# Attention tail of the decoder layer: key-before-query projection and rotation, separate PSUM banks for the last pair's output, and a reordered TensorE schedule at the cross-attention/self-attention seam

A Trainium2 kernel in raw Bass, reviewed for correctness before it was run.

## The reference

~~~python
import numpy as np
import jax
import jax.numpy as jnp
def _softmax(x, axis=-1):
    return jax.nn.softmax(x, axis=axis)
def _gelu(x):
    return jax.nn.gelu(x, approximate=True)
def _silu(x):
    return jax.nn.silu(x)
def _sigmoid(x):
    return jax.nn.sigmoid(x)
def _layernorm(x, axis=-1, eps=1e-05):
    m = jnp.mean(x, axis=axis, keepdims=True)
    v = jnp.var(x, axis=axis, keepdims=True)
    return (x - m) / jnp.sqrt(v + eps)
def _scatter_add(tgt, idx, src, axis=0):
    return tgt.at[idx].add(src)
def _segment_sum(src, seg, n):
    return jax.ops.segment_sum(src, seg, n)
kernel_name = 'mk_xattn_ffn_d1_seqx_r8_f9c058'
def setup_inputs(seed: int=0):
    np.random.seed(seed)
    _w = jnp.asarray
    def _rec_inputs():
        import jax
        import jax.numpy as jnp
        _rk = jax.random.key(seed)
        x = -0.0002928 + 1 * jax.random.normal(jax.random.fold_in(_rk, 1), (16, 56, 128), jnp.float32)
        _lenS = 56 - jax.random.randint(jax.random.fold_in(_rk, 7), (16,), 0, max(1, 56 // 4) + 1, jnp.int32)
        _lenS2 = 1500 - jax.random.randint(jax.random.fold_in(_rk, 8), (16,), 0, max(1, 1500 // 4) + 1, jnp.int32)
        _ctx_1024P = jax.random.normal(jax.random.fold_in(_rk, 11), (16, 16, 128), jnp.float32)
        _ctx_1024c = jax.random.dirichlet(jax.random.fold_in(_rk, 511), 0.3 * jnp.ones((16,), jnp.float32), (16, 1500))
        _ctx_1024t = jnp.einsum('bsk,bkd->bsd', _ctx_1024c, _ctx_1024P)
        _ctx_1024t = _ctx_1024t * jax.lax.rsqrt(jnp.mean(jnp.square(_ctx_1024t)) + 1e-12) * 0.953939
        ctx_1024 = -1.39393e-06 + 0.999914 * (_ctx_1024t + 0.3 * jax.random.normal(jax.random.fold_in(_rk, 611), (16, 1500, 128), jnp.float32))
        _validS = jnp.arange(56)[None, :] < _lenS[:, None]
        _validS2 = jnp.arange(1500)[None, :] < _lenS2[:, None]
        _causal = jnp.tril(jnp.ones((56, 56), dtype=bool))
        mask_BxSxS2_bf1 = jnp.ones((16, 56, 1500), dtype=bool)
        return (x, ctx_1024, mask_BxSxS2_bf1)
    x, ctx_1024, mask_BxSxS2_bf1 = _rec_inputs()
    def _L0_xattn_setup():
        import jax, jax.numpy as jnp
        import numpy as np
        B, S, D = (2, 256, 128)
        H, DQK, DV, DOUT = (16, 64, 64, 128)
        key = jax.random.key(seed)
        ks = jax.random.split(key, 8)
        query = jax.random.normal(ks[0], (B, S, D), dtype=jnp.float32)
        k_in = jax.random.normal(ks[1], (B, S, D), dtype=jnp.float32)
        value = jax.random.normal(ks[2], (B, S, D), dtype=jnp.float32)
        mask = jnp.ones((B, S, S), dtype=bool)
        Wq = jax.random.normal(ks[3], (H, D, DQK), dtype=jnp.float32) * np.sqrt(2.0 / (D + DQK))
        Wk = jax.random.normal(ks[4], (H, D, DQK), dtype=jnp.float32) * np.sqrt(2.0 / (D + DQK))
        Wv = jax.random.normal(ks[5], (H, D, DV), dtype=jnp.float32) * np.sqrt(2.0 / (D + DV))
        Wo = jax.random.normal(ks[6], (H * DV, DOUT), dtype=jnp.float32) * np.sqrt(2.0 / (H * DV + DOUT))
        return {'query': query, 'key': k_in, 'value': value, 'mask': mask, 'Wq': Wq, 'Wk': Wk, 'Wv': Wv, 'Wo': Wo}
    _L0_xattn_all = _L0_xattn_setup()
    _L0_xattn_in = {k: v for k, v in _L0_xattn_all.items() if k in ('Wq', 'Wk', 'Wv', 'Wo')}
    del _L0_xattn_all
    def _L0_ffn_setup():
        import jax, jax.numpy as jnp
        import numpy as np
        D = 128
        H = 16
        KV = 8
        HD = D // H
        M = 448
        E = 8
        TOPK = 2
        EPS = 1e-06
        ROPE_THETA = 10000.0
        def _rmsnorm(x, w, eps=EPS):
            xf = x.astype(jnp.float32)
            var = jnp.mean(xf * xf, axis=-1, keepdims=True)
            return (xf * jax.lax.rsqrt(var + eps)).astype(x.dtype) * w
        def _rope(q, k):
            S = q.shape[1]
            inv_freq = 1.0 / ROPE_THETA ** (jnp.arange(0, HD, 2, dtype=jnp.float32) / HD)
            ang = jnp.arange(S, dtype=jnp.float32)[:, None] * inv_freq[None, :]
            cos = jnp.concatenate([jnp.cos(ang), jnp.cos(ang)], axis=-1)[None, :, None, :]
            sin = jnp.concatenate([jnp.sin(ang), jnp.sin(ang)], axis=-1)[None, :, None, :]
            def rot_half(t):
                t1, t2 = jnp.split(t, 2, axis=-1)
                return jnp.concatenate([-t2, t1], axis=-1)
            return (q * cos + rot_half(q) * sin, k * cos + rot_half(k) * sin)
        key = jax.random.key(seed)
        ks = jax.random.split(key, 12)
        s = 0.02
        B, S = (2, 128)
        return {'x': jax.random.normal(ks[0], (B, S, D), jnp.float32), 'ln1_w': jnp.ones((D,), jnp.float32), 'ln2_w': jnp.ones((D,), jnp.float32), 'wq': jax.random.normal(ks[1], (D, H * HD), jnp.float32) * s, 'wk': jax.random.normal(ks[2], (D, KV * HD), jnp.float32) * s, 'wv': jax.random.normal(ks[3], (D, KV * HD), jnp.float32) * s, 'wo': jax.random.normal(ks[4], (H * HD, D), jnp.float32) * s, 'router_w': jax.random.normal(ks[5], (D, E), jnp.float32) * s, 'w_gate': jax.random.normal(ks[6], (E, D, M), jnp.float32) * s, 'w_up': jax.random.normal(ks[7], (E, D, M), jnp.float32) * s, 'w_down': jax.random.normal(ks[8], (E, M, D), jnp.float32) * s}
    _L0_ffn_all = _L0_ffn_setup()
    _L0_ffn_in = {k: v for k, v in _L0_ffn_all.items() if k in ('ln1_w', 'ln2_w', 'wq', 'wk', 'wv', 'wo', 'router_w', 'w_gate', 'w_up', 'w_down')}
    del _L0_ffn_all
    return {'x': x, 'ctx_1024': ctx_1024, 'mask_BxSxS2_bf1': mask_BxSxS2_bf1, 'L0_xattn_Wq': _L0_xattn_in['Wq'], 'L0_xattn_Wk': _L0_xattn_in['Wk'], 'L0_xattn_Wv': _L0_xattn_in['Wv'], 'L0_xattn_Wo': _L0_xattn_in['Wo'], 'L0_ffn_ln1_w': _L0_ffn_in['ln1_w'], 'L0_ffn_ln2_w': _L0_ffn_in['ln2_w'], 'L0_ffn_wq': _L0_ffn_in['wq'], 'L0_ffn_wk': _L0_ffn_in['wk'], 'L0_ffn_wv': _L0_ffn_in['wv'], 'L0_ffn_wo': _L0_ffn_in['wo'], 'L0_ffn_router_w': _L0_ffn_in['router_w'], 'L0_ffn_w_gate': _L0_ffn_in['w_gate'], 'L0_ffn_w_up': _L0_ffn_in['w_up'], 'L0_ffn_w_down': _L0_ffn_in['w_down']}
def reference(x, ctx_1024, mask_BxSxS2_bf1, L0_xattn_Wq, L0_xattn_Wk, L0_xattn_Wv, L0_xattn_Wo, L0_ffn_ln1_w, L0_ffn_ln2_w, L0_ffn_wq, L0_ffn_wk, L0_ffn_wv, L0_ffn_wo, L0_ffn_router_w, L0_ffn_w_gate, L0_ffn_w_up, L0_ffn_w_down):
    import jax
    import jax.numpy as jnp
    def _L0_xattn_ref(query, key, value, mask, Wq, Wk, Wv, Wo):
        import jax, jax.numpy as jnp
        import numpy as np
        B, S, D = (2, 256, 128)
        H, DQK, DV, DOUT = (16, 64, 64, 128)
        n_seq = query.shape[-2]
        q = jnp.einsum('...i,hio->...ho', query, Wq)
        k = jnp.einsum('...i,hio->...ho', key, Wk)
        v = jnp.einsum('...i,hio->...ho', value, Wv)
        scale = 1.0 / np.sqrt(n_seq).astype(np.float32)
        logits = jnp.einsum('...ihj,...khj->...hik', q, k) * scale
        neg_inf = jnp.where(mask, jnp.float32(0.0), -jnp.inf)
        logits = logits + neg_inf[..., None, :, :]
        probs = jax.nn.softmax(logits, axis=-1)
        out = jnp.einsum('...hij,...jhk->...ihk', probs, v)
        out = out.reshape(out.shape[:-2] + (H * DV,))
        return out @ Wo
    def _L0_ffn_ref(x, ln1_w, ln2_w, wq, wk, wv, wo, router_w, w_gate, w_up, w_down):
        import jax, jax.numpy as jnp
        import numpy as np
        D = 128
        H = 16
        KV = 8
        HD = D // H
        M = 448
        E = 8
        TOPK = 2
        EPS = 1e-06
        ROPE_THETA = 10000.0
        def _rmsnorm(x, w, eps=EPS):
            xf = x.astype(jnp.float32)
            var = jnp.mean(xf * xf, axis=-1, keepdims=True)
            return (xf * jax.lax.rsqrt(var + eps)).astype(x.dtype) * w
        def _rope(q, k):
            S = q.shape[1]
            inv_freq = 1.0 / ROPE_THETA ** (jnp.arange(0, HD, 2, dtype=jnp.float32) / HD)
            ang = jnp.arange(S, dtype=jnp.float32)[:, None] * inv_freq[None, :]
            cos = jnp.concatenate([jnp.cos(ang), jnp.cos(ang)], axis=-1)[None, :, None, :]
            sin = jnp.concatenate([jnp.sin(ang), jnp.sin(ang)], axis=-1)[None, :, None, :]
            def rot_half(t):
                t1, t2 = jnp.split(t, 2, axis=-1)
                return jnp.concatenate([-t2, t1], axis=-1)
            return (q * cos + rot_half(q) * sin, k * cos + rot_half(k) * sin)
        B, S, _ = x.shape
        h = _rmsnorm(x, ln1_w)
        q = (h @ wq).reshape(B, S, H, HD)
        k = (h @ wk).reshape(B, S, KV, HD)
        v = (h @ wv).reshape(B, S, KV, HD)
        q, k = _rope(q, k)
        rep = H // KV
        k = jnp.repeat(k, rep, axis=2)
        v = jnp.repeat(v, rep, axis=2)
        scores = jnp.einsum('bqhd,bkhd->bhqk', q, k) / jnp.sqrt(jnp.float32(HD))
        causal = jnp.tril(jnp.ones((S, S), bool))
        scores = jnp.where(causal[None, None], scores, jnp.finfo(scores.dtype).min)
        attn = jax.nn.softmax(scores, axis=-1)
        ao = jnp.einsum('bhqk,bkhd->bqhd', attn, v).reshape(B, S, H * HD)
        x = x + ao @ wo
        h = _rmsnorm(x, ln2_w)
        logits = h @ router_w
        probs = jax.nn.softmax(logits, axis=-1)
        topv, topi = jax.lax.top_k(probs, TOPK)
        topv = topv / jnp.sum(topv, axis=-1, keepdims=True)
        weights = jnp.sum(jax.nn.one_hot(topi, E, dtype=h.dtype) * topv[..., None], axis=-2)
        gate = jnp.einsum('bsd,edm->bsem', h, w_gate)
        up = jnp.einsum('bsd,edm->bsem', h, w_up)
        act = jax.nn.silu(gate) * up * weights[..., None]
        moe = jnp.einsum('bsem,emd->bsd', act, w_down)
        return x + moe
    x = x + _L0_xattn_ref(_layernorm(x, axis=-1), ctx_1024, ctx_1024, mask_BxSxS2_bf1, L0_xattn_Wq, L0_xattn_Wk, L0_xattn_Wv, L0_xattn_Wo)
    x = x + _L0_ffn_ref(_layernorm(x, axis=-1), L0_ffn_ln1_w, L0_ffn_ln2_w, L0_ffn_wq, L0_ffn_wk, L0_ffn_wv, L0_ffn_wo, L0_ffn_router_w, L0_ffn_w_gate, L0_ffn_w_up, L0_ffn_w_down)
    return x
_drawn_inputs = setup_inputs
def setup_inputs(seed=0):
    import zlib
    import numpy as np
    out = dict(_drawn_inputs(seed))
    spreads = {'L0_ffn_ln1_w': (1.0, 0.6), 'L0_ffn_ln2_w': (1.0, 0.6)}
    factors = {'L0_ffn_wq': 8.0,
     'L0_ffn_wk': 8.0,
     'L0_ffn_wv': 3.864,
     'L0_ffn_wo': 3.729,
     'L0_ffn_router_w': 8.0,
     'L0_ffn_w_gate': 8.0,
     'L0_ffn_w_up': 8.0,
     'L0_ffn_w_down': 8.0}
    for name, (base, spread) in spreads.items():
        noise = np.random.default_rng([zlib.crc32(name.encode()), seed]).standard_normal(out[name].shape)
        drawn = base * np.exp(spread * noise) if base else spread * noise
        out[name] = jnp.asarray(drawn.astype(out[name].dtype))
    for name, factor in factors.items():
        out[name] = (out[name] * factor).astype(out[name].dtype)
    return out
~~~

## The kernel before

This version passed the check below.

Parts that the change does not touch are left out, as marked.

~~~python
from contextlib import ExitStack
import concourse.bass as bass
from concourse import mybir
ALU = mybir.AluOpType
ACT = mybir.ActivationFunctionType
AX_X = mybir.AxisListType.X
F32 = mybir.dt.float32
F32R = mybir.dt.float32r
BF16 = mybir.dt.bfloat16
I32 = mybir.dt.int32
U8 = mybir.dt.uint8
B, SQ, D = 16, 56, 128
SK = 1500
H, DH = 16, 64
KT = 125
NT = SK // KT
HALF = H // 2 * SQ
COLS = H * SQ
UNITS = 2 * NT
SUMS = UNITS - 2
KV = 8
SMALL = 12
HA, DA, E, M = 16, 8, 8, 448
MT = 112
NM = M // MT
STEPS = E * 2 * NM
NA, LAG_E = 4, 3
AW = 2 * (2 * DA + 2)
SPLIT_AT = (2, 3, 5)
RMS_EPS = 1e-6
SCALE_A = float(1.0 / DA ** 0.5)
NP = 6
LAG = 3
PAIRS = B // 2
ROW2 = 64
ROWS = ROW2 + SQ
CH = 500
NCH = SK // CH
HP = H // 2
MAXES = HP * NCH
BIG = 2.0 ** 100
SCALE = float(1.0 / SQ ** 0.5)
LN_EPS = 1e-5
SPLIT_V = 512
MAX_COUNT = ((0, 0, 0, 0, 1, 1, 2, 2, 2, 2, 1, 2, 1, 1, 2, 1, 2, 1, 1, 2, 0, 0, 0, 0),
             (0, 0, 0, 0, 0, 1, 2, 1, 2, 2, 1, 2, 1, 2, 2, 1, 2, 1, 2, 2, 0, 0, 0, 0))
MAX_AT = [[range(sum(c[:u]), sum(c[:u + 1])) for u in range(UNITS)] for c in MAX_COUNT]
RSQRT_SEED, NEWTON_STEPS = 0x5F3759DF, 3
GSETS = 6
FOLD_AT, DEN_AT, PROJECT_AT, TURN_AT = (1, 2, 3, 4), 8, (9, 11, 12, 14, 16, 17, 19, 21), 21
TURN_ROWS_AT, QK_AT = 17, (19, 20, 21, 22)
QK_BANKS = (5, 6, 7, 4)
HEADS_FOLD = 4
HEADS_OUT = 2
def xattn_ffn_kernel(nc: bass.Bass, t, out):
    ctx, cross = ExitStack(), ExitStack()
    with ctx:
        def kept(name, shape, dtype=F32):
            return ctx.enter_context(nc.sbuf_tensor(name, shape, dtype))
        def sb(name, shape, dtype=F32):
            return cross.enter_context(nc.sbuf_tensor(name, shape, dtype))
        def sem(name):
            return ctx.enter_context(nc.semaphore(name))
# ... lines 64 to 145 left out
        def bank(name):
            return ctx.enter_context(nc.psum_tensor(name, [128, 512], F32))
# ... lines 148 to 174 left out
        s_sum = sem("s_sum")
        s_den, s_inv, s_o = sem("s_den"), sem("s_inv"), sem("s_o")
        s_y, s_y_add = sem("s_y"), sem("s_y_add")
        s_out = sem("s_out")
        s_small, s_mixed = sem("s_small"), sem("s_mixed")
        s_cast, s_twice = sem("s_cast"), sem("s_twice")
        s_zn, s_hT, s_hT_sb = sem("s_zn"), sem("s_hT"), sem("s_hT_sb")
        s_qk, s_rope, s_v, s_v_sb = sem("s_qk"), sem("s_rope"), sem("s_v"), sem("s_v_sb")
        s_kh, s_att, s_att_sub, s_att_exp = sem("s_kh"), sem("s_att"), sem("s_att_sub"), sem("s_att_exp")
        s_attT, s_attT_sb, s_ao, s_ao_sb = sem("s_attT"), sem("s_attT_sb"), sem("s_ao"), sem("s_ao_sb")
        s_aoT, s_aoT_sb, s_wo, s_z = sem("s_aoT"), sem("s_aoT_sb"), sem("s_wo"), sem("s_z")
        s_z2, s_zn2, s_h2, s_h_hi, s_h_lo = sem("s_z2"), sem("s_zn2"), sem("s_h2"), sem("s_h_hi"), sem("s_h_lo")
        s_h2_sb = sem("s_h2_sb")
        s_logits, s_lmax, s_lexp, s_gates = sem("s_logits"), sem("s_lmax"), sem("s_lexp"), sem("s_gates")
        s_gT, s_gT_hi, s_gT_lo = sem("s_gT"), sem("s_gT_hi"), sem("s_gT_lo")
        s_up_raw = [sem(f"s_up_raw{i}") for i in range(2)]
        s_down_raw = [sem(f"s_down_raw{i}") for i in range(2)]
        s_w_hi, s_w_lo = sem("s_w_hi"), sem("s_w_lo")
        s_gc, s_gc_sb = sem("s_gc"), sem("s_gc_sb")
        s_gate, s_up, s_silu, s_upw, s_actf = sem("s_gate"), sem("s_up"), sem("s_silu"), sem("s_upw"), sem("s_actf")
        s_act_hi, s_act_lo, s_down = sem("s_act_hi"), sem("s_act_lo"), sem("s_down")
        s_moe_set = sem("s_moe_set")
        s_moeT, s_moe, s_res, s_final = sem("s_moeT"), sem("s_moe"), sem("s_res"), sem("s_final")
        block = ctx.enter_context(nc.Block())
        @block.sync
        def _(sp):
            sp.wait_ge(s_set, 1)
            for half in range(2):
                sp.dma_start(x_rows[ROW2 * half:ROW2 * half + SQ, :, :],
                             t["x"].rearrange("(t two) q d -> two q t d", two=2)[half]).then_inc(s_x, 16)
            for w, name in ((wq, "wqT"), (wk, "wkT")):
                sp.dma_start(w, t[name]).then_inc(s_wqk, 16)
            for c, name in ((ident, "ident"), (row_sel, "row_sel")):
                sp.dma_start(c[:], t[name]).then_inc(s_const, 16)
            sp.dma_start(pair_sel[ROW2:ROW2 + HP], t["pair_sel"]).then_inc(s_const, 16)
            def load(b):
                sp.dma_start(raw_kT[:], t["ctxT"][b]).then_inc(s_raw_kT, 16)
                for half in range(2):
                    sp.dma_start(raw_mask[SQ * half:SQ * half + SQ], t["mask"][b]).then_inc(s_raw_mask, 16)
# ... lines 214 to 217 left out
            sp.wait_ge(s_bias_k, NCH)
            for n, w in attn_w.items():
                sp.dma_start(w[:], t[f"attn_{n}"]).then_inc(s_small, 16)
            for c, name in ((router, "router"), (ln_w, "ln_w"), (cos_t, "cos"), (sin_t, "sin"),
                            (head_sel, "head_sel"), (v_sel, "v_sel")):
                sp.dma_start(c[:], t[name]).then_inc(s_small, 16)
            with sp.Fori(1, B) as b:
# ... lines 225 to 228 left out
                for half in range(2):
                    sp.dma_start(raw_mask[SQ * half:SQ * half + SQ],
                                 t["mask"][bass.ds(b, 1)].rearrange("o p n -> (o p) n")).then_inc(s_raw_mask, 16)
            sp.wait_ge(s_o, 2 * B - 2)
            for c, name in ((causal_f, "causal"), (rank_tri, "rank_tri"), (expert_sel_f, "expert_sel")):
                sp.dma_start(c[:], t[name]).then_inc(s_mixed, 16)
# ... lines 235 to 246 left out
        def _(pe):
            banks = scores + outT
            def fold_weights(which, g):
# ... lines 250 to 253 left out
                for k in range(HEADS_FOLD):
                    mm = nc.tensor.matmul(banks[g][:, k * D:(k + 1) * D], w1[:, HEADS_FOLD * g + k, :],
                                          w2[:, HEADS_FOLD * g + k, :], start=True, stop=True)
                mm.then_inc(s_fold, 1)
            def fold_queries(pair, g):
                if g == 0:
# ... lines 260 to 262 left out
                for k in range(HEADS_FOLD):
                    mm = nc.tensor.matmul(misc[g % 2][:, k * ROWS:(k + 1) * ROWS], a_w[:, HEADS_FOLD * g + k, :], xq[:],
                                          start=True, stop=True)
                mm.then_inc(s_q, 1)
            def max_scores(b, q, d, first=False):
                c, r = d // HP, d % HP
# ... lines 269 to 297 left out
            def weigh(b, q, u, first):
# ... lines 299 to 302 left out
                if j == 0 and not first:
                    pe.wait_ge(s_o, 2 * b - 1 + half)
                pe.wait_ge(s_p_lo, UNITS * b + u + 1)
                nc.tensor.matmul(out_, v_hi[q][:, vs], p_hi[u % NP][:], start=(j == 0), stop=False)
                nc.tensor.matmul(out_, v_hi[q][:, vs], p_lo[u % NP][:], start=False, stop=False)
                nc.tensor.matmul(out_, v_lo[q][:, vs], p_hi[u % NP][:], start=False, stop=(j == NT - 1)) \
                    .then_inc(s_pv, 1)
            def denominators(b, q):
                pe.wait_ge(s_sum, SUMS * (b + 1))
                for h in range(H):
                    mm = nc.tensor.matmul(misc[1][ROW2 * q:ROW2 * q + SQ, h:h + 1], sums[q][:, h * SQ:(h + 1) * SQ],
                                          ones[0:KT, 0:1], start=True, stop=True)
                mm.then_inc(s_den, 1)
            def project(pair, g):
                if g == 1:
                    pe.wait_ge(s_inv, 2 * pair + 2)
                elif g > 1:
                    pe.wait_ge(s_y_add, H * pair + HEADS_OUT * (g - 1))
                for k in range(HEADS_OUT):
                    h = HEADS_OUT * g + k
                    mm = nc.tensor.matmul(misc[g % 2][0:ROWS, k * D:(k + 1) * D], o_pair[:, h, 0:ROWS], b_w[:, h, :],
                                          start=True, stop=True)
                mm.then_inc(s_y, 1)
            def step(b, q, pair=0, first=False, last=False):
                for u in range(UNITS):
# ... lines 328 to 337 left out
                    if u == DEN_AT and not first:
                        denominators(b - 1, 1 - q)
                    if u in PROJECT_AT and q == 0 and not first:
                        project(pair, PROJECT_AT.index(u))
                    if u == TURN_AT and not last:
                        turn_maxima(b + 1)
                    if u == TURN_ROWS_AT and last:
                        turn_rows(0, s_zn, s_hT)
                    if u in QK_AT and last:
                        query_key(0, QK_AT.index(u))
            bank = scores + outT + maxs + misc
            def turn_rows(c, done, sem_):
                for i in range(4 * c, 4 * c + 4):
                    pe.wait_ge(done, i + 1)
                    mm = nc.tensor.transpose(bank[4 + c][:, i % 4 * 128:i % 4 * 128 + 128], zn[:, i, :], ident[:])
                mm.then_inc(sem_, 1)
            def query_key(c, k):
                if k == 0:
                    pe.wait_ge(s_small, 16 * SMALL)
                    pe.wait_ge(s_hT_sb, c + 1)
                if c and k == 1:
                    pe.wait_ge(s_v_sb, 2)
                nc.tensor.matmul(bank[QK_BANKS[k]][:], attn_w[("q", "q_turned", "k", "k_turned")[k]][:],
                                 hT[:, 512 * c:512 * c + 512], start=True, stop=True).then_inc(s_qk, 1)
            for g in range(len(banks)):
                fold_weights(0, g)
            pe.wait_ge(s_const, 48)
            for i in range(PAIRS):
                pe.wait_ge(s_xn, i + 1)
                mm = nc.tensor.transpose(maxs[i // 4][:, (i % 4) * D:(i % 4) * D + D], xn[:, i, :], ident[:])
                if i % 4 == 3:
                    mm.then_inc(s_xT, 1)
            for g in range(2):
                fold_weights(1, g)
            pe.wait_ge(s_folded, len(banks))
            pe.wait_ge(s_xT_used, 2)
            for g in range(H // HEADS_FOLD):
                fold_queries(0, g)
# ... lines 376 to 389 left out
            def batch(tile, b):
                return tile[:, ROW2 * b:ROW2 * b + SQ]
            def values(c):
                pe.wait_ge(s_twice, 2 * (c + 1))
                if c:
                    pe.wait_ge(s_rope, 12)
                for b in range(8 * c, 8 * c + 8):
                    mm = nc.tensor.matmul(bank[6 + b // 4 % 2][0:2 * SQ, b % 4 * D:b % 4 * D + D],
                                          hT_twice[:, b, :], attn_w["v"][:], start=True, stop=True)
                    if b % 4 == 3:
                        mm.then_inc(s_v, 1)
            def attend(i):
                if i < 2:
                    pe.wait_ge((s_p, s_o)[i], (UNITS * B, 2 * B)[i])
                    pe.wait_ge(s_cast, 2)
                else:
                    pe.wait_ge(s_att_sub, i - 1)
                for h in range(2):
                    b = 2 * i + h
                    pe.wait_ge(s_kh, b + 1)
                    for c in range(2):
                        o = bank[2 * (i % 2) + c][ROW2 * h:ROW2 * h + SQ, 0:HALF]
                        nc.tensor.matmul(o, batch(qT, b), k_heads[b % 4][:, HP * c:HP * (c + 1), :],
                                         start=True, stop=False)
                        mm = nc.tensor.matmul(o, ident_b[:], causal[:, c * HALF:(c + 1) * HALF], start=False, stop=True)
                mm.then_inc(s_att, 1)
            def turn_attention(i):
                pe.wait_ge(s_att_exp, i + 1)
                if i:
                    pe.wait_ge(s_attT_sb, 2 * i)
                for hp in range(HA // 2):
                    mm = nc.tensor.transpose(bank[4 + hp // 4][0:2 * SQ, hp % 4 * ROWS:hp % 4 * ROWS + ROWS],
                                             att[i % 3][0:ROWS, 2 * hp:2 * hp + 2, :], ident[0:ROWS, 0:ROWS])
                mm.then_inc(s_attT, 1)
            def weigh_values(i):
                pe.wait_ge(s_attT_sb, 2 * (i + 1))
                pe.wait_ge(s_v_sb, 4)
                pe.wait_ge(s_v_ones, 1)
                if i:
                    pe.wait_ge(s_ao_sb, i)
                for hp in range(HA // 2):
                    mm = nc.tensor.matmul(bank[6][0:ROWS, AW * hp:AW * (hp + 1)], attT[i % 2][:, hp, :],
                                          v_heads[:, 2 * i:2 * i + 2, hp, :], start=True, stop=True)
                mm.then_inc(s_ao, 1)
            def turn_output(i):
                pe.wait_ge(s_ao_sb, i + 1)
                if i:
                    pe.wait_ge(s_z, i)
                nc.tensor.transpose(bank[7][:, 0:ROWS], ao[i % 2][0:ROWS, :], ident[0:ROWS, 0:ROWS]).then_inc(s_aoT, 1)
            def project_output(i):
                pe.wait_ge(s_aoT_sb, i + 1)
                nc.tensor.matmul(bank[7][0:ROWS, 128:256], aoT[i % 2][:], attn_w["o"][:], start=True, stop=True) \
                    .then_inc(s_wo, 1)
            pe.wait_ge(s_rope, 6)
            denominators(B - 1, 1)
            pe.wait_ge(s_o, 2 * B)
            for g in range(H // HEADS_OUT):
                if g == 4:
                    attend(0)
                project(PAIRS - 1, g)
            for i in range(PAIRS + 3):
                if i == 1:
                    attend(1)
                    pe.wait_ge(s_y_add, H * PAIRS)
                    values(0)
                    turn_rows(1, s_zn, s_hT)
                    for k in range(4):
                        query_key(1, k)
                    values(1)
                elif 1 < i < PAIRS:
                    attend(i)
                if 3 <= i:
                    turn_output(i - 3)
                if 1 <= i <= PAIRS:
                    turn_attention(i - 1)
                if 3 <= i:
                    project_output(i - 3)
                if 2 <= i <= PAIRS + 1:
                    weigh_values(i - 2)
            for c in range(2):
                turn_rows(c, s_zn2, s_h2)
            for i in range(PAIRS):
                pe.wait_ge(s_h2_sb, i // 4 + 1)
                mm = nc.tensor.matmul(bank[6][0:ROWS, E * i:E * i + E], hT[:, 128 * i:128 * i + ROWS], router[:],
                                      start=True, stop=True)
            mm.then_inc(s_logits, 1)
            def columns(tile, half):
                return tile[:, half * 512:half * 512 + 512].rearrange("p (b n) -> p b n", n=ROW2)[:, :, 0:SQ]
            def spread_gates(e, half):
                pe.wait_ge(s_gT_lo, 2)
                if 2 * e + half >= 1:
                    pe.wait_ge(s_gc_sb, 2 * e + half)
                nc.tensor.matmul(bank[6][0:MT, 0:HALF], expert_sel[:, e, 0:MT], columns(gateT_hi, half),
                                 start=True, stop=False)
                nc.tensor.matmul(bank[6][0:MT, 0:HALF], expert_sel[:, e, 0:MT], columns(gateT_lo, half),
# ... lines 485 to 511 left out
            def turn_back(c):
# ... lines 513 to 515 left out
                for k in range(4):
                    mm = nc.tensor.transpose(bank[7 - c][0:ROWS, D * k:D * (k + 1)],
                                             moeT[:, 128 * (4 * c + k):128 * (4 * c + k) + ROWS], ident[:])
                mm.then_inc(s_moe, 1)
            hidden(0)
            hidden(1)
            pe.wait_ge(s_gates, 1)
            for i in range(PAIRS):
                mm = nc.tensor.transpose(bank[4 + i // 4][0:E, i % 4 * 128:i % 4 * 128 + ROWS], gates[0:ROWS, i, :],
                                         ident[0:ROWS, 0:ROWS])
                if i % 4 == 3:
                    mm.then_inc(s_gT, 1)
            spread_gates(0, 0)
            for n in range(2, STEPS + LAG_E):
# ... lines 530 to 537 left out
        def _(act):
# ... lines 539 to 543 left out
            def split_keys(b, q, c):
                if c == 0:
                    act.wait_ge(s_raw_kT, 16 * (b + 1))
                nc.scalar.copy(kT_hi[q][:, c * CH:(c + 1) * CH], raw_kT[:, c * CH:(c + 1) * CH]).then_inc(s_kT_hi, 1)
            def split_values(b, q, c):
                if c == 0:
# ... lines 550 to 562 left out
            def take_queries(pair, g):
                act.wait_ge(s_q, 4 * pair + g + 1)
                hs = slice(HEADS_FOLD * SQ * g, HEADS_FOLD * SQ * (g + 1))
                folded = misc[g % 2][:, 0:HEADS_FOLD * ROWS].rearrange("p (h n) -> p h n", h=HEADS_FOLD)
                nc.scalar.copy(q_hi[0][:, hs].rearrange("p (h n) -> p h n", n=SQ), folded[:, :, 0:SQ]).then_inc(s_q_hi, 1)
                nc.scalar.copy(q_next[:, hs].rearrange("p (h n) -> p h n", n=SQ), folded[:, :, ROW2:ROWS]) \
                    .then_inc(s_q_next, 1)
            def take_next_queries(half):
                hs = slice(half * HALF, (half + 1) * HALF)
                nc.scalar.copy(q_hi[1][:, hs], q_next[:, hs]).then_inc(s_q_hi, 1)
            def exponentials(b, u, first):
                act.wait_ge(s_scores, UNITS * b + u + 1)
                nc.scalar.activation(p_hi[u % NP][:], scores[u % 2][0:KT, 0:HALF], ACT.Exp, scale=SCALE)
                if not (first and u < NP):
                    w = (u - NP) % UNITS
                    act.wait_ge(s_sum, SUMS * (b if u >= NP else b - 1) + (w - 1 if w >= 2 else w + 1))
                nc.scalar.activation(p[u % NP][:], scores[u % 2][0:KT, 0:HALF], ACT.Exp, scale=SCALE).then_inc(s_p, 1)
            def take_output(b, q, half):
                act.wait_ge(s_pv, UNITS * b + UNITS - 1 + half)
                nc.scalar.copy(o_pair[:, HP * half:HP * (half + 1), ROW2 * q:ROW2 * q + SQ],
                               outT[half][:, 0:HALF].rearrange("p (h n) -> p h n", h=HP)).then_inc(s_o, 1)
            def step(b, q, pair=0, first=False, last=False):
                n = 1 - q
# ... lines 586 to 628 left out
            def twice(c):
                act.wait_ge(s_hT_sb, c + 1)
                for k in range(2):
                    nc.scalar.copy(hT_twice[:, 8 * c:8 * c + 8, SQ * k:SQ * k + SQ],
                                   hT[:, 512 * c:512 * c + 512].rearrange("p (b n) -> p b n", n=ROW2)[:, :, 0:SQ]) \
                        .then_inc(s_twice, 1)
            twice(0)
            act.wait_ge(s_small, 16 * SMALL)
            nc.scalar.copy(v_heads[:, :, :, 2 * DA:], v_sel[:].rearrange("p (h two d) -> p h two d", two=2, d=DA)[:, :, :, 0]
                           .unsqueeze(1).to_broadcast([2 * SQ, B, HA // 2, 2])).then_inc(s_v_ones, 1)
            act.wait_ge(s_mixed, 48)
            nc.scalar.copy(causal[:], causal_f[:]).then_inc(s_cast, 1)
            nc.scalar.copy(ident_b[:], ident[0:SQ, 0:SQ]).then_inc(s_cast, 1)
            nc.scalar.copy(expert_sel[:], expert_sel_f[:]).then_inc(s_cast, 1)
            def exponentials_a(i):
                act.wait_ge(s_att_sub, i + 1)
                nc.scalar.activation(att[i % 3][0:ROWS], att[i % 3][0:ROWS], ACT.Exp, scale=SCALE_A).then_inc(s_att_exp, 1)
            def take_attT(i):
                act.wait_ge(s_attT, i + 1)
                if i >= 2:
                    act.wait_ge(s_ao, i - 1)
                for c in range(2):
                    nc.scalar.copy(attT[i % 2][:, 4 * c:4 * c + 4, :],
                                   bank[4 + c][0:2 * SQ, 0:4 * ROWS].rearrange("p (h n) -> p h n", h=4)) \
                        .then_inc(s_attT_sb, 1)
            def take_aoT(i):
                act.wait_ge(s_aoT, i + 1)
                if i >= 2:
                    act.wait_ge(s_wo, i - 1)
                nc.scalar.copy(aoT[i % 2][:], bank[7][:, 0:ROWS]).then_inc(s_aoT_sb, 1)
            for i in range(PAIRS + 3):
                if i == 1:
                    twice(1)
                if 3 <= i:
                    take_aoT(i - 3)
                if i < PAIRS:
                    exponentials_a(i)
                if 1 <= i <= PAIRS:
                    take_attT(i - 1)
            def split_expert(e, k):
                act.wait_ge((s_up_raw, s_up_raw, s_down_raw)[k][e % 2], 16 * (e // 2 + 1))
                if e >= 2:
                    act.wait_ge(s_down if k == 2 else s_up, 2 * NM * (e - 1))
                if k < 2:
                    nc.scalar.copy(up_hi[e % 2][:, k, :], up_raw[e % 2][:, k, :]).then_inc(s_w_hi, 1)
                else:
                    nc.scalar.copy(down_hi[e % 2][:], down_raw[e % 2][:]).then_inc(s_w_hi, 1)
            def take_gates(e, half):
                n = 2 * e + half
                act.wait_ge(s_gc, n + 1)
                if n >= 2:
                    act.wait_ge(s_upw, NM * (n - 1))
                nc.scalar.copy(gate_cols[n % 2][:], bank[6][0:MT, 0:HALF]).then_inc(s_gc_sb, 1)
            def silu_of(n):
                act.wait_ge(s_gate, n + 1)
# ... lines 684 to 686 left out
            def high(n):
                act.wait_ge(s_actf, n + 1)
                if n >= NA:
                    act.wait_ge(s_down, n - NA + 1)
                nc.scalar.copy(act_hi[n % NA][:], act_f[n % NA][:]).then_inc(s_act_hi, 1)
            def take_sum(c):
                act.wait_ge(s_moe_set, 1)
# ... lines 694 to 698 left out
            for c in range(2):
                act.wait_ge(s_h2_sb, c + 1)
                nc.scalar.copy(h_hi[:, 512 * c:512 * c + 512], hT[:, 512 * c:512 * c + 512]).then_inc(s_h_hi, 1)
            act.wait_ge(s_lmax, 1)
            nc.scalar.activation(gates[0:ROWS], gates[0:ROWS], ACT.Exp).then_inc(s_lexp, 1)
# ... lines 704 to 722 left out
        def _(dve):
# ... lines 724 to 805 left out
            def add_heads(pair, g, last=False):
                rows = x_rows[0:ROWS, bass.ds(pair, 1), :].rearrange("p o n -> p (o n)")
                if last:
                    dve.wait_ge(s_y, H // HEADS_OUT * pair + g + 1)
                for k in range(HEADS_OUT):
                    h = HEADS_OUT * g + k
                    if h == 0:
                        dve.wait_ge(s_inv, 2 * (pair + 1))
                    else:
                        dve.wait_ge(s_y_add, H * pair + h)
                    ins = nc.vector.scalar_tensor_tensor(
                        out=rows if h == H - 1 else y_rows[0:ROWS, :], in0=misc[g % 2][0:ROWS, k * D:(k + 1) * D],
                        scalar=inv[0:ROWS, h:h + 1], in1=y_rows[0:ROWS, :] if h else rows,
                        op0=ALU.mult, op1=ALU.add)
                    ins.then_inc(s_y_add, 1)
            mean_sq, inv_rms = nrm[:, 2, :], nrm[:, 3, :]
# ... lines 822 to 824 left out
            def squares(first, end):
                for i in range(first, end):
                    nc.vector.tensor_tensor_reduce(out=zn[:, i, :], in0=z[:, i, :], in1=z[:, i, :], scale=1.0,
                                                   scalar=0.0, op0=ALU.mult, op1=ALU.add,
                                                   accum_out=nrm[:, 2, i:i + 1]).then_inc(s_square, 1)
            def mean_squares(first, end):
                then(nc.vector.tensor_scalar(mean_sq[:, first:end], mean_sq[:, first:end], 1.0 / D, RMS_EPS,
                                             ALU.mult, ALU.add))
            def rmsnorm(first, end, sem_):
                for i in range(first, end):
                    nc.vector.tensor_scalar(zn[:, i, :], z[:, i, :], nrm[:, 3, i:i + 1], None, ALU.mult).then_inc(sem_, 1)
            bank = scores + outT + maxs + misc
            def take_turned(which, c, done, sem_):
                dve.wait_ge(done, c + 1)
                nc.vector.tensor_scalar(hT[:, 512 * c:512 * c + 512], bank[4 + c][:], ln_w[:, which:which + 1], None,
                                        ALU.mult).then_inc(sem_, 1)
            def rotate(c, k):
                dst, at = (qT, kT)[k], 6 * c + 3 * k
                dve.wait_ge(s_qk, 4 * c + 2 * k + 2)
                for j, (o, table) in enumerate(((turn_a, cos_t), (turn_b, sin_t))):
                    if at:
                        dve.wait_ge(s_rope, at)
                    nc.vector.tensor_tensor(o[:].rearrange("p (b n) -> p b n", n=ROW2),
                                            bank[QK_BANKS[2 * k + j]][:].rearrange("p (b n) -> p b n", n=ROW2),
                                            table[:].unsqueeze(1).to_broadcast([D, 8, ROW2]), ALU.mult) \
                        .then_inc(s_rope, 1)
                dve.wait_ge(s_rope, at + 2)
                nc.vector.tensor_tensor(dst[:, 512 * c:512 * c + 512], turn_a[:], turn_b[:], ALU.add).then_inc(s_rope, 1)
            def norms_step(u):
                done = PAIRS - 1
                late = [w[:, 0:done] for w in (nrm[:, 0, :], nrm[:, 1, :], mean_sq, inv_rms)]
                if u == 3:
                    dve.wait_ge(s_y_add, H * done)
# ... lines 858 to 923 left out
            def place_values(c):
                for g in (2 * c, 2 * c + 1):
                    dve.wait_ge(s_v, g + 1)
                    nc.vector.tensor_tensor(
# ... lines 928 to 931 left out
                        .then_inc(s_v_sb, 1)
            for g in range(H // HEADS_OUT):
                add_heads(PAIRS - 1, g, last=True)
            dve.wait_ge(s_y_add, H * PAIRS)
# ... lines 936 to 949 left out
                dve.wait_ge(s_att, i + 1)
                s_ = [bank[2 * (i % 2) + c][0:ROWS, 0:HALF].rearrange("p (h n) -> p h n", h=HP) for c in range(2)]
                then(*[nc.vector.tensor_reduce(att_max[0:ROWS, i, HP * c:HP * c + HP], s_[c], AX_X, ALU.max)
                       for c in range(2)])
                if i >= 3:
                    dve.wait_ge(s_attT, i - 2)
                for c in range(2):
                    ins = nc.vector.tensor_tensor(
                        att[i % 3][0:ROWS, HP * c:HP * c + HP, :], s_[c],
                        att_max[0:ROWS, i, HP * c:HP * c + HP].unsqueeze(2).to_broadcast([ROWS, HP, SQ]), ALU.subtract)
                ins.then_inc(s_att_sub, 1)
            def take_ao(i):
                dve.wait_ge(s_ao, i + 1)
                if i >= 2:
                    dve.wait_ge(s_aoT, i - 1)
                own = [bank[6][ROW2 * h:ROW2 * h + SQ, 0:AW * HA // 2]
                       .rearrange("p (h b n) -> p h b n", b=2, n=2 * DA + 2)[:, :, h, :] for h in range(2)]
                inv_ = [att_inv[ROW2 * h:ROW2 * h + SQ, i, :].rearrange("p (h two) -> p h two", two=2) for h in range(2)]
                then(*[nc.vector.reciprocal(inv_[h], own[h][:, :, 2 * DA:]) for h in range(2)])
                for h in range(2):
                    ins = nc.vector.tensor_tensor(
                        ao[i % 2][ROW2 * h:ROW2 * h + SQ, :].rearrange("p (h two d) -> p h two d", two=2, d=DA),
                        own[h][:, :, 0:2 * DA].rearrange("p h (two d) -> p h two d", d=DA),
                        inv_[h].unsqueeze(3).to_broadcast([SQ, HA // 2, 2, DA]), ALU.mult)
                ins.then_inc(s_ao_sb, 1)
            def add_attention(i):
                dve.wait_ge(s_wo, i + 1)
                nc.vector.tensor_tensor(z[0:ROWS, i, :], bank[7][0:ROWS, 128:256], z[0:ROWS, i, :], ALU.add) \
                    .then_inc(s_z, 1)
                dve.wait_ge(s_z, i + 1)
                squares(i, i + 1)
            for i in range(PAIRS + 4):
                if 4 <= i:
                    add_attention(i - 4)
                if i < PAIRS:
                    subtract_max(i)
                if i == 0:
                    rotate(1, 0)
                    rotate(1, 1)
                    place_values(1)
                if 2 <= i <= PAIRS + 1:
                    take_ao(i - 2)
            dve.wait_ge(s_square, 2 * PAIRS)
# ... lines 993 to 1001 left out
            def split_expert(e, k):
                dve.wait_ge(s_w_hi, 3 * e + k + 1)
                if k < 2:
                    nc.vector.tensor_tensor(up_lo[e % 2][:, k, :], up_raw[e % 2][:, k, :], up_hi[e % 2][:, k, :],
                                            ALU.subtract).then_inc(s_w_lo, 1)
                else:
                    nc.vector.tensor_tensor(down_lo[e % 2][:], down_raw[e % 2][:], down_hi[e % 2][:],
                                            ALU.subtract).then_inc(s_w_lo, 1)
# ... lines 1010 to 1013 left out
            R = [ROWS, PAIRS, E]
# ... lines 1015 to 1040 left out
            for n in range(STEPS):
# ... lines 1042 to 1053 left out
                if n == 2 * NM:
                    nc.vector.tensor_tensor(z[0:ROWS], z[0:ROWS], x_rows[0:ROWS], ALU.add).then_inc(s_res, 1)
            dve.wait_ge(s_res, 1)
            for c in range(2):
# ... lines 1058 to 1062 left out
        def _(pool):
            for q in range(2):
                nc.gpsimd.memset(bias_k[q][0:ROW2, :].bitcast(F32), 0.0).then_inc(s_gset, 1)
                nc.gpsimd.memset(bias_k[q][ROW2:ROW2 + HP, :].bitcast(F32), 1.0).then_inc(s_gset, 1)
            pool.wait_ge(s_gset, GSETS - 2)
            nc.gpsimd.memset(o_pair[:], 0.0).then_inc(s_gset, 1)
            nc.gpsimd.memset(inv[:], 0.0).then_inc(s_gset, 1)
            def split_values(b, q, c):
                pool.wait_ge(s_v_hi, NCH * b + c + 1)
                cs = slice(c * SPLIT_V, (c + 1) * SPLIT_V)
                nc.gpsimd.tensor_tensor(v_lo[q][:, cs], raw_v[:, cs], v_hi[q][:, cs], ALU.subtract).then_inc(s_v_lo, 1)
            def split_keys(b, q, c):
                pool.wait_ge(s_kT_hi, NCH * b + c + 1)
                nc.gpsimd.tensor_tensor(kT_lo[q][:, c * CH:(c + 1) * CH], raw_kT[:, c * CH:(c + 1) * CH],
                                        kT_hi[q][:, c * CH:(c + 1) * CH], ALU.subtract).then_inc(s_kT_lo, 1)
            def sum_probabilities(b, q, u):
                acc = sums[q][:, u % 2 * HALF:u % 2 * HALF + HALF]
                pool.wait_ge(s_p, UNITS * b + u + 1)
                if u < 4:
                    nc.gpsimd.tensor_tensor(acc, p[u - 2][:], p[u][:], ALU.add).then_inc(s_sum, 1)
                else:
                    pool.wait_ge(s_sum, SUMS * b + u - 3)
                    nc.gpsimd.tensor_tensor(acc, acc, p[u % NP][:], ALU.add).then_inc(s_sum, 1)
            def step(b, q, last=False):
                for u in range(UNITS):
                    if u >= 2:
                        sum_probabilities(b, q, u)
                    if u in (7, 9, 11) and not last:
                        split_keys(b + 1, 1 - q, (u - 7) // 2)
                    if u in (14, 16, 18) and not last:
                        split_values(b + 1, 1 - q, (u - 14) // 2)
            for c in range(NCH):
                split_keys(0, 0, c)
            for c in range(NCH):
                split_values(0, 0, c)
            step(0, 0)
            with pool.Fori(0, PAIRS - 1) as i:
                step(2 * i + 1, 1)
                step(2 * i + 2, 0)
            step(B - 1, 1, last=True)
            for b in range(B):
                if b % 8 == 0:
                    pool.wait_ge(s_rope, 6 * (b // 8 + 1))
                if b >= 4:
                    pool.wait_ge(s_att, (b - 4) // 2 + 1)
                nc.gpsimd.tensor_tensor(k_heads[b % 4][:],
                                        kT[:, ROW2 * b:ROW2 * b + SQ].unsqueeze(1).to_broadcast([D, HA, SQ]),
                                        head_sel[:].unsqueeze(2).to_broadcast([D, HA, SQ]), ALU.mult).then_inc(s_kh, 1)
            pool.wait_ge(s_gates, 1)
            nc.gpsimd.memset(moeT[:], 0.0).then_inc(s_moe_set, 1)
            for n in range(STEPS):
                pool.wait_ge(s_act_hi, n + 1)
                if n >= NA:
                    pool.wait_ge(s_down, n - NA + 1)
                nc.gpsimd.tensor_tensor(act_lo[n % NA][:], act_f[n % NA][:], act_hi[n % NA][:], ALU.subtract) \
                    .then_inc(s_act_lo, 1)
def _constants():
    import numpy as np
# ... lines 1121 to 1127 left out
    cos = np.tile(np.cos(angle), (1, 2 * HA)).T
    sin = np.tile(np.concatenate([-np.sin(angle), np.sin(angle)], axis=1), (1, HA)).T
    causal = np.where(np.arange(SQ)[None, :] > np.arange(SQ)[:, None], np.float32(-BIG), np.float32(0.0))
    v_sel = np.zeros((2, SQ, HA // 2, 2, DA), np.float32)
    v_sel[0, :, :, 0], v_sel[1, :, :, 1] = 1.0, 1.0
    expert_sel = np.zeros((E, E, 128), np.float32)
    expert_sel[np.arange(E), np.arange(E)] = 1.0
    return {"cos": cos.astype(np.float32), "sin": sin.astype(np.float32),
            "causal": np.tile(causal, (1, HA)).astype(np.float32), "v_sel": v_sel.reshape(2 * SQ, D),
# ... lines 1137 to 1139 left out
def kernel(x, ctx_1024, mask_BxSxS2_bf1, L0_xattn_Wq, L0_xattn_Wk, L0_xattn_Wv, L0_xattn_Wo, L0_ffn_ln1_w,
# ... lines 1141 to 1171 left out
    t = {n: nc.dram_tensor(f"in_{n}", a.shape, mybir.dt.from_np(a.dtype), kind="ExternalInput").ap()
         for n, a in arrays.items()}
    out = nc.dram_tensor("out", (B, SQ, D), F32, kind="ExternalOutput").ap()
# ... lines 1175 to 1178 left out
~~~

## The change

The change shortens the dependency chain around the self-attention block. Keys are projected and rotated before queries, so GpSimd can start building `k_heads` after three rotation steps instead of six. The last pair's weighted values, transposed output and output projection get banks 0, 2 and 3 through `out_banks`. The last two pairs can then be turned and projected back to back on TensorE without waiting for each other's bank to be drained.

~~~diff
--- before.py
+++ after.py
@@ -194,8 +194,10 @@
         s_gate, s_up, s_silu, s_upw, s_actf = sem("s_gate"), sem("s_up"), sem("s_silu"), sem("s_upw"), sem("s_actf")
         s_act_hi, s_act_lo, s_down = sem("s_act_hi"), sem("s_act_lo"), sem("s_down")
         s_moe_set = sem("s_moe_set")
         s_moeT, s_moe, s_res, s_final = sem("s_moeT"), sem("s_moe"), sem("s_res"), sem("s_final")
+        def out_banks(i):
+            return (6, 7, 7) if i < PAIRS - 1 else (0, 2, 3)
         block = ctx.enter_context(nc.Block())
         @block.sync
         def _(sp):
             sp.wait_ge(s_set, 1)
@@ -356,9 +358,9 @@
                     pe.wait_ge(s_small, 16 * SMALL)
                     pe.wait_ge(s_hT_sb, c + 1)
                 if c and k == 1:
                     pe.wait_ge(s_v_sb, 2)
-                nc.tensor.matmul(bank[QK_BANKS[k]][:], attn_w[("q", "q_turned", "k", "k_turned")[k]][:],
+                nc.tensor.matmul(bank[QK_BANKS[k]][:], attn_w[("k", "k_turned", "q", "q_turned")[k]][:],
                                  hT[:, 512 * c:512 * c + 512], start=True, stop=True).then_inc(s_qk, 1)
             for g in range(len(banks)):
                 fold_weights(0, g)
             pe.wait_ge(s_const, 48)
@@ -424,31 +426,25 @@
             def weigh_values(i):
                 pe.wait_ge(s_attT_sb, 2 * (i + 1))
                 pe.wait_ge(s_v_sb, 4)
                 pe.wait_ge(s_v_ones, 1)
-                if i:
+                if 0 < i < PAIRS - 1:
                     pe.wait_ge(s_ao_sb, i)
                 for hp in range(HA // 2):
-                    mm = nc.tensor.matmul(bank[6][0:ROWS, AW * hp:AW * (hp + 1)], attT[i % 2][:, hp, :],
+                    mm = nc.tensor.matmul(bank[out_banks(i)[0]][0:ROWS, AW * hp:AW * (hp + 1)], attT[i % 2][:, hp, :],
                                           v_heads[:, 2 * i:2 * i + 2, hp, :], start=True, stop=True)
                 mm.then_inc(s_ao, 1)
             def turn_output(i):
                 pe.wait_ge(s_ao_sb, i + 1)
-                if i:
+                if 0 < i < PAIRS - 1:
                     pe.wait_ge(s_z, i)
-                nc.tensor.transpose(bank[7][:, 0:ROWS], ao[i % 2][0:ROWS, :], ident[0:ROWS, 0:ROWS]).then_inc(s_aoT, 1)
+                nc.tensor.transpose(bank[out_banks(i)[1]][:, 0:ROWS], ao[i % 2][0:ROWS, :], ident[0:ROWS, 0:ROWS]) \
+                    .then_inc(s_aoT, 1)
             def project_output(i):
                 pe.wait_ge(s_aoT_sb, i + 1)
-                nc.tensor.matmul(bank[7][0:ROWS, 128:256], aoT[i % 2][:], attn_w["o"][:], start=True, stop=True) \
-                    .then_inc(s_wo, 1)
-            pe.wait_ge(s_rope, 6)
-            denominators(B - 1, 1)
-            pe.wait_ge(s_o, 2 * B)
-            for g in range(H // HEADS_OUT):
-                if g == 4:
-                    attend(0)
-                project(PAIRS - 1, g)
-            for i in range(PAIRS + 3):
+                nc.tensor.matmul(bank[out_banks(i)[2]][0:ROWS, 128:256], aoT[i % 2][:], attn_w["o"][:],
+                                 start=True, stop=True).then_inc(s_wo, 1)
+            for i in range(PAIRS + 1):
                 if i == 1:
                     attend(1)
                     pe.wait_ge(s_y_add, H * PAIRS)
                     values(0)
@@ -463,10 +459,15 @@
                 if 1 <= i <= PAIRS:
                     turn_attention(i - 1)
                 if 3 <= i:
                     project_output(i - 3)
-                if 2 <= i <= PAIRS + 1:
+                if 2 <= i:
                     weigh_values(i - 2)
+            weigh_values(PAIRS - 1)
+            for i in (PAIRS - 2, PAIRS - 1):
+                turn_output(i)
+            for i in (PAIRS - 2, PAIRS - 1):
+                project_output(i)
             for c in range(2):
                 turn_rows(c, s_zn2, s_h2)
             for i in range(PAIRS):
                 pe.wait_ge(s_h2_sb, i // 4 + 1)
@@ -654,9 +655,9 @@
             def take_aoT(i):
                 act.wait_ge(s_aoT, i + 1)
                 if i >= 2:
                     act.wait_ge(s_wo, i - 1)
-                nc.scalar.copy(aoT[i % 2][:], bank[7][:, 0:ROWS]).then_inc(s_aoT_sb, 1)
+                nc.scalar.copy(aoT[i % 2][:], bank[out_banks(i)[1]][:, 0:ROWS]).then_inc(s_aoT_sb, 1)
             for i in range(PAIRS + 3):
                 if i == 1:
                     twice(1)
                 if 3 <= i:
@@ -838,9 +839,9 @@
                 dve.wait_ge(done, c + 1)
                 nc.vector.tensor_scalar(hT[:, 512 * c:512 * c + 512], bank[4 + c][:], ln_w[:, which:which + 1], None,
                                         ALU.mult).then_inc(sem_, 1)
             def rotate(c, k):
-                dst, at = (qT, kT)[k], 6 * c + 3 * k
+                dst, at = (kT, qT)[k], 6 * c + 3 * k
                 dve.wait_ge(s_qk, 4 * c + 2 * k + 2)
                 for j, (o, table) in enumerate(((turn_a, cos_t), (turn_b, sin_t))):
                     if at:
                         dve.wait_ge(s_rope, at)
@@ -961,9 +962,9 @@
             def take_ao(i):
                 dve.wait_ge(s_ao, i + 1)
                 if i >= 2:
                     dve.wait_ge(s_aoT, i - 1)
-                own = [bank[6][ROW2 * h:ROW2 * h + SQ, 0:AW * HA // 2]
+                own = [bank[out_banks(i)[0]][ROW2 * h:ROW2 * h + SQ, 0:AW * HA // 2]
                        .rearrange("p (h b n) -> p h b n", b=2, n=2 * DA + 2)[:, :, h, :] for h in range(2)]
                 inv_ = [att_inv[ROW2 * h:ROW2 * h + SQ, i, :].rearrange("p (h two) -> p h two", two=2) for h in range(2)]
                 then(*[nc.vector.reciprocal(inv_[h], own[h][:, :, 2 * DA:]) for h in range(2)])
                 for h in range(2):
@@ -973,9 +974,9 @@
                         inv_[h].unsqueeze(3).to_broadcast([SQ, HA // 2, 2, DA]), ALU.mult)
                 ins.then_inc(s_ao_sb, 1)
             def add_attention(i):
                 dve.wait_ge(s_wo, i + 1)
-                nc.vector.tensor_tensor(z[0:ROWS, i, :], bank[7][0:ROWS, 128:256], z[0:ROWS, i, :], ALU.add) \
+                nc.vector.tensor_tensor(z[0:ROWS, i, :], bank[out_banks(i)[2]][0:ROWS, 128:256], z[0:ROWS, i, :], ALU.add) \
                     .then_inc(s_z, 1)
                 dve.wait_ge(s_z, i + 1)
                 squares(i, i + 1)
             for i in range(PAIRS + 4):
@@ -1101,9 +1102,9 @@
                 step(2 * i + 2, 0)
             step(B - 1, 1, last=True)
             for b in range(B):
                 if b % 8 == 0:
-                    pool.wait_ge(s_rope, 6 * (b // 8 + 1))
+                    pool.wait_ge(s_rope, 6 * (b // 8) + 3)
                 if b >= 4:
                     pool.wait_ge(s_att, (b - 4) // 2 + 1)
                 nc.gpsimd.tensor_tensor(k_heads[b % 4][:],
                                         kT[:, ROW2 * b:ROW2 * b + SQ].unsqueeze(1).to_broadcast([D, HA, SQ]),
~~~

## The check

The check is the build for the chip, then a run in the instruction-level simulator with its race detector on. The run must end, and the outputs must be finite and agree with the reference within bounds. The ways it can end:

A. it passes
B. a data race: two accesses to the same memory (SBUF, PSUM or DRAM) that nothing orders, a PSUM bank conflict among them
C. a semaphore race: a wait that different increments can meet, or an increment or clear that is not ordered with a wait and can change what the wait sees
D. deadlock or hang: instructions wait on each other for ever, whether the build finds the cycle, the simulator stops, or the run times out
E. NaN or inf turns up in an output or on the way
F. wrong values: finite, but they differ from the reference by more than the check allows
G. a read of memory that was never written or still holds another tile's data, or an access out of bounds
H. the build refuses the kernel: no space, an operand or instruction that the hardware rules do not allow, or a check of the builder such as low-precision accumulation
I. the chip stops the program with an error

## The review, before the run

**TensorE sequence at the seam (least trust).** The hunk that rewrites `project_output` also deletes these lines:

- `pe.wait_ge(s_rope, 6)`
- `denominators(B - 1, 1)`
- `pe.wait_ge(s_o, 2 * B)`
- the loop over `g` that holds `attend(0)` and `project(PAIRS - 1, g)`

No other hunk puts them back. The next statement is `for i in range(PAIRS + 1):`, whose trip 0 now emits nothing.

Counting `s_y`:
- `project` in `step` runs only under `q == 0 and not first`, that is for b = 2, 4, ..., 14. That is 7 pairs of 8 groups, so `s_y` ends at 56.
- VectorE calls `add_heads(PAIRS - 1, g, last=True)`, which waits `s_y >= H // HEADS_OUT * pair + g + 1` = 8·7+0+1 = 57. Nothing supplies the 57th increment.

Counting `s_den`:
- `denominators(b - 1, 1 - q)` inside `step` covers batches 0 to 14, so `s_den` ends at 15. The last batch's `inv` has no source.

Counting `s_y_add`:
- It stands at 16·7 = 112.
- On trip 1 TensorE runs `attend(1)` and then `pe.wait_ge(s_y_add, H * PAIRS)`, which asks for 128. Only the blocked `add_heads` could raise it.

VectorE therefore waits on TensorE for the `denominators(B - 1, 1)` that is never issued. TensorE waits on VectorE for its sums.

Counting `s_att`:
- `attend` now runs for i = 1 to 7, so `s_att` ends at 7 while `subtract_max(7)` waits for 8. This would hang by itself even if the projections were restored.
- Pair 0's scores are also never computed. The first increment would release `subtract_max(0)` on banks 0 and 1, while `attend(1)` wrote banks 2 and 3.

**`qT` ordering.** GpSimd now waits `6 * (b // 8) + 3`, which proves only that `kT` is rotated. `attend(1)` waits for `s_o`, `s_cast` and `s_kh`. None of these directly proves that `rotate(0, 1)` has written `qT`; the deleted `s_rope >= 6` did. If the omitted VectorE lines place `rotate(0, 1)` after the last `p_lo`, the read of `qT` in `attend(1)` is unordered, and a happens-before detector could report it before the stall. If it stands before that `p_lo`, `s_p_lo` orders it through the last `weigh`. This is the main rival outcome.

**Key/query swap.** The weights become `("k", "k_turned", "q", "q_turned")` and the destinations `(kT, qT)`. Banks 5 and 6 feed `rotate(c, 0)`, and banks 7 and 4 feed `rotate(c, 1)`. This agrees. GpSimd's thresholds of 3 and 9 match three increments per rotation. For the second half, `values(1)` still holds TensorE to `s_rope >= 12`. Safe.

**`out_banks`.** Pair 7 uses banks 0, 2 and 3.
- Bank 0 last held `attend(6)` and banks 2 and 3 held `attend(7)`. `weigh_values(7)` waits `s_attT_sb >= 16`, which follows `s_att_exp` and `s_att_sub` for all pairs, so those scores have been read.
- All writers and readers use the same helper: `weigh_values` with `take_ao`, `turn_output` with `take_aoT`, `project_output` with `add_attention`. Safe.

**Reordered tail, had it been reached.**
- `turn_output(7)` needs `s_ao_sb >= 8`. `take_ao(7)` needs `s_aoT >= 6`, already met by `turn_output(5)`.
- `take_aoT(7)` needs `s_wo >= 6`, met by `project_output(5)`.
- No cycle here. `aoT[i % 2]` and `ao[i % 2]` alternate correctly for pairs 6 and 7.

**Shapes, dtypes, space.** Bank slices keep their old widths: 144 columns for the weighted values, 120 for the turned output and 128:256 for the projection. No new tensor is allocated. Nothing for the build to refuse.

**Numerics.** Unchanged in form. The run does not reach the output.

Chances: A 1%, B 14%, C 1%, D 80%, E 1%, F 1%, G 1%, H 1%, I 0%.

Forecast: D

## The result

The version failed with a data race.

~~~text
RaceCondition: Single-core race (core 0)
READ(qT) without proper synchronization with prior op WRITE(qT) which is DVE instruction #1503, but this READ is only synchronized with DVE instructions through #1500.
Prior Instruction I-5165 : DVE TensorTensor wait:S[s_rope]>=5 out=[dt.float32@qT_set:[[1024, 128], [1, 512]]] in=[dt.float32@turn_a_set:[[512, 128], [1, 512]], dt.float32@turn_b_set:[[512, 128], [1, 512]]] op=AluOpType.add  update:S[s_rope]++1
Current Instruction I-1653 :  PE Matmult wait:S[s_kh]>=3 out=[dt.float32@outT0_set:[[512, 56], [1, 448]]] in=[dt.float32@k_heads2_set:[[896, 128], [1, 448]], dt.float32@qT_set+128:[[1024, 128], [1, 56]]] start_tensor_calc=True stop_tensor_calc=False tile_size=(128, 64) tile_position=(0, 0) 
~~~

## The repair

A later version passed the same check. Against the failing version:

~~~diff
--- before.py
+++ after.py
@@ -437,18 +437,25 @@
                 pe.wait_ge(s_ao_sb, i + 1)
                 if 0 < i < PAIRS - 1:
                     pe.wait_ge(s_z, i)
                 nc.tensor.transpose(bank[out_banks(i)[1]][:, 0:ROWS], ao[i % 2][0:ROWS, :], ident[0:ROWS, 0:ROWS]) \
                     .then_inc(s_aoT, 1)
             def project_output(i):
                 pe.wait_ge(s_aoT_sb, i + 1)
                 nc.tensor.matmul(bank[out_banks(i)[2]][0:ROWS, 128:256], aoT[i % 2][:], attn_w["o"][:],
                                  start=True, stop=True).then_inc(s_wo, 1)
+            pe.wait_ge(s_rope, 6)
+            denominators(B - 1, 1)
+            pe.wait_ge(s_o, 2 * B)
+            for g in range(H // HEADS_OUT):
+                if g == 4:
+                    attend(0)
+                project(PAIRS - 1, g)
             for i in range(PAIRS + 1):
                 if i == 1:
                     attend(1)
                     pe.wait_ge(s_y_add, H * PAIRS)
                     values(0)
                     turn_rows(1, s_zn, s_hT)
                     for k in range(4):
                         query_key(1, k)
                     values(1)
~~~

## Why

The fault is the deletion of the block that stood before TensorE's pair loop, together with a weaker wait on GpSimd. Before the change, at least two routes told TensorE that the first half of `qT` was written. One was the direct `pe.wait_ge(s_rope, 6)`. The other ran through `k_heads`: GpSimd waited `s_rope >= 6` and then raised `s_kh`. The change removed the first and lowered the second to `6 * (b // 8) + 3`.

`rotate(0, 0)` now writes `kT` and brings `s_rope` to 3. `rotate(0, 1)` has `at = 3`. Its two multiplies make 4 and 5, and its add waits for `at + 2` = 5, writes `qT` and makes 6. That is the prior instruction in the message: a DVE add with `wait:S[s_rope]>=5` and output `qT_set`.

With `attend(0)` gone, the first attention matmul on TensorE is in `attend(1)`. There `b = 2 * i + h` is 2 for `h = 0`. This gives the wait `s_kh >= 3`, the tile `k_heads[2]`, the `qT` offset 64·2 = 128 and, for `c = 0`, the bank `bank[2]`, which is `outT[0]`. The message shows all four.

Of `s_rope`, GpSimd's third increment of `s_kh` carries only the wait for 3, which the `kT` add meets. The message says TensorE was synchronized with DVE through #1500 while the `qT` add is #1503. The gap of three fits the two multiplies and the add of `rotate(0, 1)`. No other wait in `attend(1)` (`s_o >= 2 * B`, `s_cast >= 2`) brought TensorE any further.

The deletion also starves the semaphores. `s_y` stops at 56 while `add_heads` waits for 57. `s_y_add` stops at 112 while TensorE waits for 128. `s_att` would end at 7 where `subtract_max(7)` waits for 8. In TensorE's code order `attend(1)` stands before `pe.wait_ge(s_y_add, H * PAIRS)`, so the unordered read was executed and reported first. The hang that should follow is not run.

In the repair, `pe.wait_ge(s_rope, 6)` removes the reported race. The sixth increment comes from the `qT` add itself, and the wait now stands ahead of every `attend`. This is a real ordering and does not merely quiet the detector. The second half of `qT` needed nothing new, because `values(1)` waits `s_rope >= 12` before `attend(2)`.

The other restored lines answer the counts. By the code, the `s_y_add` waits in the `project` calls before `attend(0)` would order this read too: TensorE issues those projections after `s_rope >= 6`, so VectorE must run `rotate(0, 1)` before the last pair's `add_heads`. `denominators(B - 1, 1)` and the `project(PAIRS - 1, g)` loop bring back the missing `s_den` and `s_y` increments. `attend(0)` brings back pair 0's scores and the eighth `s_att`. `s_o >= 2 * B` is also waited for inside `attend(1)`. A version with only the `s_rope` wait restored would lose this race and, by the counts, still hang; not run.

The repair leaves the key-before-query swap, the GpSimd threshold of 3, `out_banks` and the reordered tail as they were, and the whole passed. Those parts are therefore not the fault once the wait is there.

The message also bears on where `rotate(0, 1)` stands relative to the last `p_lo`. `attend(1)` waits `s_o >= 2 * B`, which needs every `weigh`, so TensorE had already waited for the last `s_p_lo`. If VectorE raises `s_p_lo`, in lines left out here, the last `p_lo` stands no later than #1500 and so before the `qT` add.

## On a chip

Yes by the skill's architecture overview: engines run independently and unsynchronized concurrent access to the same memory is a real hazard, so TensorE could read `qT` before VectorE has rotated it and compute wrong scores. By the counts in the code the program would then also stall, with VectorE waiting for `s_den` at 16 and TensorE for `s_y_add` at 128; neither was run on a chip.

## The review in hindsight

The review found the deleted block and named the very race: the GpSimd wait "proves only that `kT` is rotated", and "the deleted `s_rope >= 6` did" order `qT`. It still chose D and gave B 14%.

The step that went wrong is the ranking. It proved a hang and treated it as the first failure, conceding only that a detector "could report it before the stall". Its own list of waits had the answer on order. TensorE runs `attend(1)` before `pe.wait_ge(s_y_add, H * PAIRS)`. The first matmul of `attend(1)` waits there for `s_o`, `s_cast` and `s_kh >= 3`, none of which depends on the missing projections. So the unordered read is executed before TensorE stalls.

The open point was whether an earlier `s_p_lo` already covered `rotate(0, 1)`, and that order lies in omitted lines. The visible code leaned towards the race: `rotate(0, 1)` waits for `s_qk >= 4`, whose last increment TensorE issues at unit 22 of 24.

The semaphore counts agree with the repair, which restores the missing increments. The bank analysis and the tail order agree with it too: it keeps those parts and passes.

## What to carry to other kernels

When a wait is lowered so that one consumer can start earlier, list everything its old value ordered for later engines: here `s_kh` had also carried the news that `qT` was written. When a block of waits and work disappears, check both the increments it produced and the reads its waits protected. If both a race and a hang follow, walk both engines in code order: if both unordered accesses are reached before the waits that block their engines, the race can be reported before the hang.
